# A change to a kernel

A Trainium2 kernel in raw Bass. Each change is traced through the code before it is run; then its result is given, and at the end why.

## The inputs

From the reference program:

~~~python
kernel_name = 'mk_adaln_ffn_d2_seqx_r8_31f2a5'
~~~

The reference program's inputs, by name, type and shape:

~~~text
x: float32 [4, 256, 256]
fside_BxSxS_0: float32 [4, 256, 256]
cond_512: float32 [4, 64]
L0_cond_w: float32 [256]
L0_cond_u: float32 [256]
L0_ffn_ln_w: float32 [256]
L0_ffn_ff_ln_w: float32 [256]
L0_ffn_wq: float32 [256, 2048]
L0_ffn_wk: float32 [256, 512]
L0_ffn_wv: float32 [256, 512]
L0_ffn_wo: float32 [2048, 256]
L0_ffn_gate_w: float32 [256, 8]
L0_ffn_w1: float32 [8, 256, 896]
L0_ffn_w3: float32 [8, 256, 896]
L0_ffn_w2: float32 [8, 896, 256]
L1_cond_w: float32 [256]
L1_cond_u: float32 [256]
L1_ffn_w_gate: float32 [704, 256]
L1_ffn_w_up: float32 [704, 256]
L1_ffn_w_down: float32 [256, 704]
L1_ffn_up_reorder_index: int32 [256]
L1_ffn_down_reorder_index: int32 [704]
~~~

## The kernel

This version passes the check below. Parts that the changes do not touch are left out, as marked.

~~~python
import numpy as np
import concourse.bass as bass
from concourse import mybir
from contextlib import ExitStack
F32 = mybir.dt.float32
F16 = mybir.dt.float16
I32 = mybir.dt.int32
U32 = mybir.dt.uint32
ALU = mybir.AluOpType
ACT = mybir.ActivationFunctionType
AX = mybir.AxisListType
P = 128
B, S, D = 4, 256, 256
TT = S // P
NT = B * TT
C = D // P
H, KVH, HD = 16, 4, 128
# ... lines 18 to 24 left out
INTER = 704
IQ = 88
NI = INTER // IQ
IH = INTER // 2
WS = 64.0
EPS = 1e-5
QKV = (H + 2 * KVH) * HD
PAIR = 2 * S
# ... lines 33 to 38 stand in the diff
MAGIC = 1.5 * 2.0 ** 20
FP8_LEAST = 2.0 ** -6
GROUPS = ((0, 1), (1, 1), (2, 2), (4, 2), (6, 2))
def constants():
# ... lines 43 to 46 left out
    rope = np.stack([np.concatenate([cos, cos]), np.concatenate([-sin, sin])], 1) / WS
    diag = np.where(np.arange(P)[None, :] > np.arange(P)[:, None], -1e38, 0.0)
    mask = np.concatenate([diag, np.zeros((P, P)), diag], 1)
    before = (np.arange(P)[:, None] < np.arange(P)[None, :]).astype(np.float32)
# ... lines 51 to 56 left out
def build(nc, t, out):
    ctx = ExitStack()
    with ctx:
        def sb(name, shape, dt=F32):
            return ctx.enter_context(nc.sbuf_tensor(name, shape, dt))
        def sem(name):
            return ctx.enter_context(nc.semaphore(name))
        def cut(region, offset, count, dt=F32):
            v = region[:, offset:offset + count]
            return v if dt == F32 else v.bitcast(dt)
        CN = P + BLK + P + P + NE + MT + P + NT + 2 * S
        con = sb("con", [P, CN])
        ident = con[:, 0:P]
        mask = con[:, P:P + BLK]
        before = con[:, P + BLK:2 * P + BLK]
# ... lines 72 to 80 left out
        rope_sin = con[:, o + S:o + 2 * S]
        stage_words = C * QKV
        wreg = sb("wreg", [P, RING * WEXP + 512])
        stage = cut(wreg, 0, stage_words).rearrange("p (c n) -> p c n", c=C)
        stage_wo = cut(wreg, 0, H * D).rearrange("p (h n) -> p h n", h=H)
        qkv16 = cut(wreg, stage_words, C * QKV, F16).rearrange("p (s c n) -> p s c n", s=2, c=C)
        wo16 = cut(wreg, 2 * stage_words, H * D, F16).rearrange("p (s h n) -> p s h n", s=2, h=H)
        breg = sb("breg", [P, 3 * 2 * PAIR + 2 * 4 * BLK])
        t1, t2, qr = (cut(breg, k * 2 * PAIR, 2 * PAIR).rearrange("p (k n) -> p k n", k=2) for k in range(3))
        pr = cut(breg, 6 * PAIR, 4 * BLK).rearrange("p (k b n) -> p k b n", k=2, b=2)
        pT = cut(breg, 6 * PAIR + 4 * BLK, 4 * BLK, F16).rearrange("p (k s b n) -> p k s b n", k=2, s=2, b=2)
        areg = sb("areg", [P, 4096 + 4096 + 2048 + 8192])
# ... lines 93 to 102 stand in the diff
        def recurrence_buffers(base):
            return (two_rows(base, 2), two_rows(base + 2048, 2), two_rows(base + 4096), two_rows(base + 5120),
# ... lines 105 to 110 stand in the diff
        hh = cut(areg, 1920, FF)
        hhT = cut(areg, 2816, FF, F16).rearrange("p (s c n) -> p s c n", s=2, c=FC)
# ... lines 113 to 128 left out
        x0 = sb("x0", [P, NT, D])
# ... lines 130 to 132 left out
        wln = sb("wln", [P, C])
# ... lines 134 to 136 left out
        tf = sb("tf", [P, 6, B])
        dec = sb("dec", [P, 2, 2, C])
        decay = sb("decay", [P, 2, C, B])
# ... lines 140 to 148 left out
        hot_tile = cut(breg, 4096, NT * MT, F16).rearrange("p (k n) -> p k n", n=MT)
        rows = cut(breg, 0, 2048)
# ... lines 151 to 157 stand in the diff
        winv = sb("winv", [P, NI])
        wscale = sb("wscale", [P, 3, NI])
        didx = sb("didx", [IQ, NI], I32)
        pb2 = ctx.enter_context(nc.psum_tensor("pb2", [P, 2, 512], F32))
        pb = [pb2[:, i, :] for i in range(2)]
        sc2 = ctx.enter_context(nc.psum_tensor("sc2", [P, 2, 512], F32))
        pt2 = ctx.enter_context(nc.psum_tensor("pt2", [P, 2, 512], F32))
        po = ctx.enter_context(nc.psum_tensor("po", [P, 512], F32))
        pw = ctx.enter_context(nc.psum_tensor("pw", [P, 512], F32))
# ... lines 167 to 190 left out
        scale_dram = nc.dram_tensor("scale_dram", (2 * INTER + D,), F32).ap()
        ys_dram = nc.dram_tensor("ys_dram", (SLOTS, D), F32).ap()
# ... lines 193 to 198 stand in the diff
            "score_done max_done exp_done recip_done norm_done pT_done pThi_done pTlo_done "
            "av_done ohi_done olo_done zeros_ready wo_step wo_done x1a_done "
# ... lines 201 to 209 left out
        s_x = [sem(f"x_in{b}") for b in range(B)]
# ... lines 211 to 216 left out
        def tokens(a, b):
            return a[b].rearrange("(i p) d -> p i d", p=P)
# ... lines 219 to 233 left out
        def _(sp):
# ... lines 235 to 241 left out
            with nc.allow_non_contiguous_dma(reason="short vectors, one element a partition"):
                sp.dma_start(wln[:, :], t["L0_ffn_ln_w"].rearrange("(c p) -> p c", p=P)).then_inc(s["norm_in"], 16)
# ... lines 244 to 249 left out
            for b in range(B):
                sp.dma_start(x_in[:, b].rearrange("p (i d) -> p i d", i=TT), tokens(t["x"], b)).then_inc(s_x[b], 16)
            at = 0
# ... lines 253 to 261 stand in the diff
                sp.wait_ge(s["h2_ready"], i + 1)
                sp.dma_start(h2_dram[i * P:(i + 1) * P, :], h2[:, i, :]).then_inc(s["h2_out"], 16)
            sp.wait_ge(s["wo_done"], 2)
            load_expert(sp, 1)
            load_expert(sp, 2)
            sp.wait_ge(s["tmap_ready"], 1)
            for e in range(NE):
                if e >= RING:
                    last = sp.value_load(endi[0:1, e - RING:e - RING + 1], min_val=1, max_val=MT + 1)
                    sp.wait_ge(s["down_done"], last)
                    load_expert(sp, e)
                sp.wait_ge(s_w[e % RING], 48 * (e // RING + 1))
                sp.sem_inc(s["w_ready"], 1)
            for i in range(NT):
                sp.wait_ge(s["yo_ready"], i + 1)
                sp.dma_start(out.rearrange("b s d -> (b s) d")[i * P:(i + 1) * P, :], yo[:, i % 2]).then_inc(s_o[i % 2], 16)
# ... lines 278 to 285 stand in the diff
            x_slot = {4: piece(weight, 0, 0, 1), 5: piece(weight, 0, 1, 1), 7: piece(ratio, 0, 0), 10: piece(weight, 1, 0, 1),
                      11: piece(weight, 1, 1, 1), 13: piece(ratio, 1, 0), 16: piece(ratio, 2, 0), 19: piece(down, 0, 1),
                      20: piece(down, 1, 1)}
            y_slot = {3: piece(weight, 0, 0, 0), 4: piece(weight, 0, 1, 0), 7: piece(ratio, 0, 1), 9: piece(weight, 1, 0, 0),
                      10: piece(weight, 1, 1, 0), 13: piece(ratio, 1, 1), 16: piece(ratio, 2, 1), 18: piece(down, 0, 0),
# ... lines 291 to 300 stand in the diff
            for b in range(B):
                pe.wait_ge(s_f[b], 16)
# ... lines 303 to 309 left out
            def keep_clock(bank, count):
                for _ in range(count):
                    nc.tensor.matmul(bank.rearrange("p (a n) -> p a n", a=4), zeros[:, :],
# ... lines 313 to 320 stand in the diff
                                                   cond_buf[0][4][:, c * S + i * P:c * S + (i + 1) * P], ident)
# ... lines 322 to 337 stand in the diff
                    last = nc.tensor.matmul(bank, w(a), m(b), start=first and k == 0, stop=final and k == 2)
                return last
            def proj(n, bank, col, pair):
                for c in range(C):
                    last = split_products(bank[:, :], lambda a: qkv16[:, a, c, col:col + HD],
                                          lambda a: hT[:, a, c, pair * PAIR:(pair + 1) * PAIR], c == 0, c == C - 1)
                last.then_inc(s["proj_done"], 1)
            pe.wait_ge(s["zeros_ready"], 2)
# ... lines 346 to 371 stand in the diff
                        o, w = (0, P) if qb == 0 else (P, 2 * P)
                        last = nc.tensor.matmul(sc2[:, b, o:o + w], qr[:, buf, b * S + qb * P:b * S + (qb + 1) * P],
                                                kT[:, kv, pair * PAIR + b * S:pair * PAIR + b * S + w],
                                                start=True, stop=True)
                last.then_inc(s["score_done"], 1)
            def prob_transposes(u, buf):
                pe.wait_ge(s["norm_done"], u + 1)
                if u >= 1:
                    pe.wait_ge(s["pTlo_done"], u)
                for b in range(2):
                    for k in range(3):
                        last = nc.tensor.transpose(pt2[:, b, k * P:(k + 1) * P], pr[:, buf, b, k * P:(k + 1) * P], ident)
                last.then_inc(s["pT_done"], 1)
            def weighted_values(u, buf):
# ... lines 386 to 391 stand in the diff
                        o, w = (0, S) if kb == 0 else (2 * P, P)
                        last = split_products(po[:, b * S + kb * P:b * S + kb * P + w],
# ... lines 394 to 411 left out
            def project_out(u):
# ... lines 413 to 421 left out
                for i in range(4):
                    last = split_products(wo_banks[i // 2][:, i % 2 * D:(i % 2 + 1) * D], lambda a: oT[:, u % 2, a, i * P:(i + 1) * P],
                                          lambda a: wo16[:, a, h, :], False, h == H - 1 and i % 2 == 1)
                last.then_inc(s["wo_step"], 1)
# ... lines 426 to 449 stand in the diff
                    route_transposes(i)
                if i >= 1:
# ... lines 452 to 454 left out
            nc.tensor.matmul(po[:, 256:256 + NT * NE], ones, MK, start=True, stop=True).then_inc(s["rank_done"], 1)
# ... lines 456 to 627 left out
        def _(act):
            links = [0]
            def link(ins):
                links[0] += 1
                ins.then_inc(s["act_link"], 1)
                act.wait_ge(s["act_link"], links[0])
# ... lines 634 to 638 left out
            def exponential_of_keys(n, parity, bufs):
                E = bufs[0][:, parity]
# ... lines 641 to 647 left out
            def exponentials_of_batch(n, parity, bufs):
                exponential_of_keys(n, parity, bufs)
                exponential_of_sums(n, parity, bufs)
# ... lines 651 to 654 left out
            nc.scalar.activation(tf[:, 1, :], tf[:, 0, :], ACT.Exp, scale=-1.0).then_inc(s["tf_exp"], 1)
            link(nc.scalar.activation(dec[:, 0, :, :], wu[:, 0:4:2, :], ACT.Exp))
            nc.scalar.activation(dec[:, 1, :, :], dec[:, 0, :, :], ACT.Exp, scale=-1.0).then_inc(s["dec_exp"], 1)
# ... lines 658 to 660 left out
            exponentials_of_batch(1, 1, cond_buf[0])
# ... lines 662 to 678 stand in the diff
                act.wait_ge(s["rstd_ready"], b + 1)
                if b >= 1:
                    act.wait_ge(s["hTp_done"], b)
                for i in range(TT):
                    k = b * TT + i
                    last = nc.scalar.activation(xn[:, i * D:(i + 1) * D], x0[:, k, :], ACT.Copy, scale=ssq[:, 2, k:k + 1])
                last.then_inc(s["xn_ready"], 1)
            def hidden_high(b):
                act.wait_ge(s["hTp_done"], b + 1)
                for c in range(C):
# ... lines 689 to 705 stand in the diff
                if n >= 2:
                    act.wait_ge(s["radd_done"], n - 1)
                nc.scalar.copy(t2[0:HH, parity, :], bank[HH:HD, :])
                nc.scalar.copy(t2[HH:HD, parity, :], bank[0:HH, :]).then_inc(s["swap_done"], 1)
            def exponentials(u, parity):
# ... lines 711 to 719 left out
            def pT_high(u, parity):
                act.wait_ge(s["pT_done"], u + 1)
                if u >= 2:
                    act.wait_ge(s["av_done"], u - 1)
                nc.scalar.copy(pT[:, parity, 0], pt2[:, :, 0:BLK]).then_inc(s["pThi_done"], 1)
            def o_high(u):
                act.wait_ge(s["av_done"], u + 1)
# ... lines 727 to 736 stand in the diff
                nc.scalar.activation(wo16[:, 0, hs], stage_wo[:, hs], ACT.Copy, scale=WS).then_inc(s["wohi_done"], 1)
# ... lines 738 to 756 stand in the diff
                act.wait_ge(s["h2T_done"], i + 1)
                if i >= 2:
                    act.wait_ge(s["gate_tile"], i - 1)
                nc.scalar.copy(h2T[:, i % 2, :], pb[i % 2][:, 0:D]).then_inc(s["h2T_copied"], 1)
# ... lines 761 to 916 left out
        def _(dve):
            links = [0]
            V = nc.vector
            def link(ins):
                links[0] += 1
                ins.then_inc(s["dve_link"], 1)
                dve.wait_ge(s["dve_link"], links[0])
            def clamp_keys(b):
                dve.wait_ge(s["fT_copied"], b + 1)
                if b >= 2:
                    dve.wait_ge(s["u_used"], b - 1)
                V.tensor_scalar(cond_buf[0][0][:, b % 2, 1, :], fT[:, b, :], 30.0, None, ALU.min).then_inc(s["kmin_ready"], 1)
# ... lines 929 to 943 left out
            def scans(E, fwd, bwd, decay_of):
                for c in range(C):
                    a = decay_of(c).to_broadcast([P, S])
                    for k in range(2):
# ... lines 948 to 950 left out
                        last = V.tensor_tensor_scan(out=bwd[:, k, c * S:(c + 1) * S][:, ::-1], data0=a, data1=src[:, ::-1],
                                                    initial=0.0, op0=ALU.mult, op1=ALU.add)
                return last
            def mixing_ratio(b):
                E2, U2, fwd, bwd, rat = cond_buf[0]
# ... lines 956 to 959 left out
                V.tensor_tensor(fwd[:, :, :], fwd[:, :, :], U2[:, b % 2], ALU.add).then_inc(s["u_used"], 1)
# ... lines 961 to 967 left out
            def first_input(b):
                dve.wait_ge(s["sg_exp"], b + 1)
                dve.wait_ge(s["rat_done"], b + 1)
                V.tensor_tensor(x0[:, TT * b:TT * (b + 1), :].rearrange("p i n -> p (i n)"), sc2[:, b % 2, :], sg[:, b, :], ALU.mult)\
                    .then_inc(s["x0_ready"], 1)
            def hidden_low(b):
                dve.wait_ge(s["hi_done"], b + 1)
                if b == 0:
                    dve.wait_ge(s["norm_in"], 48)
                for c in range(C):
# ... lines 978 to 991 stand in the diff
                if w == 2:
                    return stage[:, c, h0 * HD + q:h1 * HD:2].rearrange("p (h i) -> p h i", i=HD // 2)
                return qkv16[:, w, c, h0 * HD:h1 * HD].rearrange("p (h q i) -> p h q i", q=2, i=HD // 2)[:, :, q, :]
            def low_lanes(c, q, h0, h1):
                return V.scalar_tensor_tensor(lanes(1, c, q, h0, h1), lanes(2, c, q, h0, h1), WS, lanes(0, c, q, h0, h1),
                                              ALU.mult, ALU.subtract)
            for c in range(C):
                for q in range(2):
# ... lines 1000 to 1006 stand in the diff
                    dve.wait_ge(s["radd_done"], n - 1)
# ... lines 1008 to 1032 stand in the diff
                dve.wait_ge(s["recip_done"], u + 1)
                inverse = sums[:, parity, 1, :].rearrange("p (b q) -> p b q", b=2)
# ... lines 1035 to 1039 left out
            def row_max(u, parity):
                dve.wait_ge(s["score_done"], u + 1)
# ... lines 1042 to 1044 left out
                for b in range(2):
                    for qb in range(2):
                        o, w = (0, P) if qb == 0 else (P, 2 * P)
                        k = 2 * b + qb
                        last = V.tensor_tensor_reduce(out=pr[:, parity, b, o:o + w], in0=sc2[:, b, o:o + w], in1=mask[:, o:o + w],
                                                      scale=-SCALE, scalar=3e38, op0=ALU.add, op1=ALU.min,
                                                      accum_out=mx[:, parity, k:k + 1])
                last.then_inc(s["max_done"], 1)
            def pT_low(u, parity):
                dve.wait_ge(s["pThi_done"], u + 1)
                V.tensor_tensor(pT[:, parity, 1], pt2[:, :, 0:BLK], pT[:, parity, 0], ALU.subtract).then_inc(s["pTlo_done"], 1)
            def o_low(u):
                dve.wait_ge(s["ohi_done"], u + 1)
                V.tensor_tensor(oT[:, u % 2, 1, :], po[:, :], oT[:, u % 2, 0, :], ALU.subtract).then_inc(s["olo_done"], 1)
            def residual(pair, k):
                dve.wait_ge(s["wo_done"], pair + 1)
                rows = x0[:, 4 * pair + 2 * k:4 * pair + 2 * k + 2, :].rearrange("p i n -> p (i n)")
                V.scalar_tensor_tensor(rows, wo_banks[k][:, :], 1.0 / (WS * WS), rows, ALU.mult, ALU.add).then_inc(s["x1a_done"], 1)
            def wo_low(u):
                hs = slice(u * 4, u * 4 + 4)
                dve.wait_ge(s["wohi_done"], u + 1)
                V.scalar_tensor_tensor(wo16[:, 1, hs], stage_wo[:, hs], WS, wo16[:, 0, hs], ALU.mult, ALU.subtract).then_inc(s["wolo_done"], 1)
            def second_norm(i):
# ... lines 1068 to 1091 stand in the diff
            for i in range(4, NT):
                second_norm(i)
# ... lines 1094 to 1191 left out
                def add():
                    link(V.tensor_tensor(fwd[:, :, :], fwd[:, :, :], bwd[:, :, :], ALU.add))
                    V.tensor_tensor(fwd[:, :, :], fwd[:, :, :], U2[:, parity], ALU.add).then_inc(s["u_used"], 1)
                    dve.wait_ge(s["u_used"], n + 1)
                    link(V.tensor_scalar(fwd[:, 1, :], fwd[:, 1, :], 1e-8, None, ALU.max))
                def invert(c):
                    return V.reciprocal(bwd[:, 1, c * S:(c + 1) * S], fwd[:, 1, c * S:(c + 1) * S])
                def divide():
                    link(invert(1))
                    dve.wait_ge(s["rat_done"], n)
                    V.scalar_tensor_tensor(rat, fwd[:, 0, :], tf[:, 5, b:b + 1], bwd[:, 1, :], ALU.mult, ALU.mult)\
                        .then_inc(s["ratT_ready"], 1)
# ... lines 1204 to 1216 left out
                def divide():
                    link(V.tensor_tensor(r3, r3, wi.rearrange("p (k a) -> p k a", a=1).to_broadcast([q, k, n]), ALU.mult))
# ... lines 1219 to 1359 left out
        def _(pool):
            G = nc.gpsimd
            links = [0]
            def link(ins):
                links[0] += 1
                ins.then_inc(s["pool_link"], 1)
                pool.wait_ge(s["pool_link"], links[0])
# ... lines 1367 to 1372 left out
            def recurrence_inputs(l, b):
                n = l * B + b
                E, U = cond_buf[l][0][:, b % 2], cond_buf[l][1][:, b % 2]
# ... lines 1376 to 1381 left out
                    G.tensor_tensor(E[:, 0, :], E[:, 1, :], fT[:, b, :], ALU.mult).then_inc(s["e_ready"], 1)
# ... lines 1383 to 1389 left out
                if l == 1:
                    G.tensor_tensor(E[:, 0, :], E[:, 1, :], fT[:, b, :], ALU.mult)
# ... lines 1392 to 1423 stand in the diff
            def gather_rows(name):
                for c in range(NI):
# ... lines 1426 to 1438 left out
            def send_scales(m):
                q, k, at = (IQ, NI, m * INTER) if m < 2 else (P, C, 2 * INTER)
# ... lines 1441 to 1463 left out
            def fold_scales(m):
                G.tensor_tensor(fold[m], q1w[:, m], srow[:, m * INTER:(m + 1) * INTER].rearrange("p (a n) -> p a n", a=1)
                                .to_broadcast([P, C, INTER]), ALU.mult).then_inc(s["fold_ready"], 1)
            pool.wait_ge(s["scale_out"], 32)
# ... lines 1468 to 1473 stand in the diff
            gather_tiles(19, 20)
            pool.wait_ge(s["rq_ready"], 3)
# ... lines 1476 to 1516 left out
~~~

## The check

Each version is built for the chip and then run in the instruction-level simulator with its race detector on. The run must end, and the outputs must be finite and agree with the reference within bounds. A version can fail by a data race, a semaphore race, a deadlock, NaN or inf, wrong values, a read of memory that it has not written, or a refusal by the build. The simulator fills memory that was never written with NaN and refuses most reads of bytes that still belong to an earlier tile.

## Change 1, to the kernel above

~~~diff
--- before.py
+++ after.py
@@ -33,6 +33,15 @@
 KU = 2 * KVH
 QU = 2 * H
 LAG = 6
+FIRST = 2
+HEADS = tuple([("q", u) for u in range(14)] + [("k", 4), ("q", 14), ("k", 5), ("q", 15), ("k", 6), ("k", 7)] + [("q", u) for u in range(16, QU)])
+STEP_OF = {u: t for t, (kind, u) in enumerate(HEADS) if kind == "q"}
+UNIT_AT = {t: u for u, t in STEP_OF.items()}
+STEPS = len(HEADS) + LAG
+TURN = STEP_OF[H - 1] + LAG + 1
+RATIO_AT = {4: (2, 0), 5: (2, 1), 8: (3, 0), 9: (3, 1)}
+HIDDEN_AT = {8: (2, 0), 9: (2, 1), 12: (3, 0), 13: (3, 1)}
+OUT_WEIGHTS_AT = {5: 0, 8: 1, 11: 2, 14: 3}
 SCALE = float(HD) ** -0.5
 BLK = 3 * P
 FP8_MAX = 448.0
@@ -93,10 +102,8 @@
         kT = cut(areg, 0, 4096).rearrange("p (h n) -> p h n", h=KVH)
         v16 = cut(areg, 4096, 4096, F16).rearrange("p (s i n) -> p s i n", s=2, i=NT)
         hT = cut(areg, 8192, 2048, F16).rearrange("p (s c n) -> p s c n", s=2, c=C)
-        oT = cut(areg, 10240, 1024, F16).rearrange("p (k s n) -> p k s n", k=2, s=2)
+        oT = cut(areg, 16896, 1024, F16).rearrange("p (k s n) -> p k s n", k=2, s=2)
         f_tok = cut(areg, 0, 2048).rearrange("p (b i n) -> p b i n", b=B, i=TT)
-        xn = cut(areg, 2048, 512)
-        sg = cut(areg, 2560, 2048).rearrange("p (b n) -> p b n", b=B)
         def two_rows(offset, sets=1):
             v = cut(areg, offset, sets * 1024)
             return v.rearrange("p (q k n) -> p q k n", q=sets, k=2) if sets > 1 else v.rearrange("p (k n) -> p k n", k=2)
@@ -105,6 +112,10 @@
                     cut(areg, base + 6144, 512))
         cond_buf = (recurrence_buffers(10240), recurrence_buffers(6912))
         x_in = sb("x_in", [P, B, TT * D])
+        sg = x_in
+        w_up = sb("w_up", [P, C * INTER])
+        xn = cut(w_up, 0, 512)
+        square = cut(w_up, 512, TT * D).rearrange("p (i n) -> p i n", i=TT)
         xs = [cut(areg, at, D) for at in (0, D, 13568, 13568 + D)]
         xsT = cut(areg, 512, 2 * D).rearrange("p (k n) -> p k n", k=2)
         silu_out = cut(areg, 1024, FF)
@@ -151,7 +162,6 @@
         grid = cut(breg, 2048, 2048)
         rq = cut(breg, 4096, 1024, F16)
         fold = [cut(breg, m * 2048, C * INTER).rearrange("p (c n) -> p c n", c=C) for m in range(2)]
-        w_up = sb("w_up", [P, C * INTER])
         w_fold = [cut(region, 0, C * INTER, F16).rearrange("p (s c n) -> p s c n", s=2, c=C)
                   for region in (x_in.rearrange("p b n -> p (b n)"), w_up)]
         wmax = sb("wmax", [P, NI])
@@ -193,6 +203,7 @@
         names = (
             "ident_in con_in par_in norm_in qkv_in wo_in didx_in rows_in h2_out scale_out scale_in "
             "act_link dve_link pool_link dve_paused "
+            "rath_done x0h_ready hTh_done hih_done hloh_done "
             "fT_done fT_copied kmin_ready ek_ready e_ready tfsum tf_exp dec_exp sg_exp ku_ready uexp_ready u_ready u_used "
             "ratT_ready rat_done x0_ready ssq_ready rstd_ready xn_ready hTp_done hi_done hlo_done "
             "qkvhi_done qkvlo_done wohi_done wolo_done proj_done rope_done swap_done sin_done radd_done v_done vhi_done vlo_done "
@@ -253,9 +264,12 @@
             for n, w in (("L0_ffn_wq", H * HD), ("L0_ffn_wk", KVH * HD), ("L0_ffn_wv", KVH * HD)):
                 sp.dma_start(stage[:, :, at:at + w], t[n].rearrange("(c p) n -> p c n", p=P)).then_inc(s["qkv_in"], 16)
                 at += w
-            sp.wait_ge(s["qkvhi_done"], 1)
-            sp.wait_ge(s["qkvlo_done"], 2)
+            sp.wait_ge(s["qkvhi_done"], 2)
+            sp.wait_ge(s["qkvlo_done"], 5)
             sp.dma_start(stage_wo, t["L0_ffn_wo"].rearrange("(h p) n -> p h n", p=P)).then_inc(s["wo_in"], 16)
+            sp.wait_ge(s["x0_ready"], B)
+            for b in range(B):
+                sp.dma_start(x_in[:, b].rearrange("p (i d) -> p i d", i=TT), tokens(t["x"], b)).then_inc(s_x[b], 16)
             sp.wait_ge(s["wolo_done"], 4)
             load_expert(sp, 0)
             for i in range(NT):
@@ -278,8 +292,8 @@
             for k in range(2):
                 sp.wait_ge(s_o[k], 16 * NT // 2)
         def attention_steps(step):
-            for u in range(QU + LAG):
-                step(u, u % 2)
+            for at in range(STEPS):
+                step(at)
         def side_pieces(ratio, weight, down):
             def piece(f, *a):
                 return lambda bank: f(*a, bank)
@@ -291,10 +305,12 @@
                       19: piece(down, 1, 0), 22: piece(ratio, 3, 1)}
             return x_slot, y_slot
         wo_banks = (pb[1], pw)
-        def query_bank(u):
-            return pb[u % 2] if u < LAG else pb[0]
-        def within(u, lag):
-            return lag <= u < QU + lag
+        def head_bank(r):
+            return pb[r % 2] if r < KVH + LAG else pb[0]
+        def unit_at(at, lag):
+            return UNIT_AT.get(at - lag)
+        def head_at(at):
+            return HEADS[at] if at < len(HEADS) else (None, None)
         @block.tensor
         def _(pe):
             pe.wait_ge(s["ident_in"], 16)
@@ -313,8 +329,6 @@
                                      zeros.rearrange("p (a n) -> p a n", a=1).to_broadcast([P, 4, P]), start=True, stop=True)
             def ratio_transposes(n):
                 pe.wait_ge(s["ratT_ready"], n + 1)
-                if n >= 2:
-                    pe.wait_ge(s["x0_ready"], n - 1)
                 for i in range(TT):
                     for c in range(C):
                         last = nc.tensor.transpose(sc2[:, n % 2, i * D + c * P:i * D + (c + 1) * P],
@@ -322,16 +336,30 @@
                 last.then_inc(s["rat_done"], 1)
             def hidden_transposes(b):
                 pe.wait_ge(s["xn_ready"], b + 1)
-                if b >= 2:
-                    pe.wait_ge(s["hlo_done"], b - 1)
                 for c in range(C):
                     for i in range(TT):
                         last = nc.tensor.transpose(pt2[:, b % 2, c * S + i * P:c * S + (i + 1) * P],
                                                    xn[:, i * D + c * P:i * D + (c + 1) * P], ident)
                 last.then_inc(s["hTp_done"], 1)
-            for b in range(B):
+            for b in range(FIRST):
                 ratio_transposes(b)
                 hidden_transposes(b)
+            def ratio_half(b, i):
+                pe.wait_ge(s["ratT_ready"], b + 1)
+                pe.wait_ge(s["x0_ready"], b)
+                if i == 1:
+                    pe.wait_ge(s["x0h_ready"], b - FIRST + 1)
+                for c in range(C):
+                    last = nc.tensor.transpose(sc2[:, c, BLK:BLK + P], cond_buf[0][4][:, c * S + i * P:c * S + (i + 1) * P], ident)
+                last.then_inc(s["rath_done" if i == 0 else "rat_done"], 1)
+            def hidden_half(b, i):
+                pe.wait_ge(s["xn_ready"], b + 1)
+                pe.wait_ge(s["hlo_done"], b)
+                if i == 1:
+                    pe.wait_ge(s["hloh_done"], b - FIRST + 1)
+                for c in range(C):
+                    last = nc.tensor.transpose(pt2[:, c, BLK:BLK + P], xn[:, i * D + c * P:i * D + (c + 1) * P], ident)
+                last.then_inc(s["hTh_done" if i == 0 else "hTp_done"], 1)
             def split_products(bank, w, m, first=True, final=True):
                 order = ((0, 0), (0, 1), (1, 0))
                 for k, (a, b) in enumerate(order):
@@ -346,26 +374,29 @@
             keep_clock(po[:, :], 12)
             pe.wait_ge(s["con_in"], 16)
             pe.wait_ge(s["norm_in"], 48)
-            pe.wait_ge(s["hlo_done"], B)
-            pe.wait_ge(s["hi_done"], B)
+            pe.wait_ge(s["hlo_done"], FIRST)
+            pe.wait_ge(s["hi_done"], FIRST)
             pe.wait_ge(s["qkvhi_done"], 1)
             pe.wait_ge(s["qkvlo_done"], 1)
             pe.wait_ge(s["fT_copied"], B)
-            for n in range(KU):
+            def value_products(n, bank):
+                for c in range(C):
+                    last = split_products(bank[:, :], lambda a: hT[:, a, c, n * P:(n + 1) * P],
+                                          lambda a: qkv16[:, a, c, (H + KVH) * HD:QKV], c == 0, c == C - 1)
+                last.then_inc(s["v_done"], 1)
+            for n in range(KVH):
                 if n >= 2:
                     pe.wait_ge(s["swap_done"], n - 1)
-                proj(n, pb[n % 2], H * HD + (n % KVH) * HD, n // KVH)
+                proj(n, pb[n % 2], H * HD + n * HD, 0)
                 if n >= 2:
                     pe.wait_ge(s["vlo_done"], n - 1)
-                for c in range(C):
-                    last = split_products((po, pw)[n % 2][:, :], lambda a: hT[:, a, c, n * P:(n + 1) * P],
-                                          lambda a: qkv16[:, a, c, (H + KVH) * HD:QKV], c == 0, c == C - 1)
-                last.then_inc(s["v_done"], 1)
-            pe.wait_ge(s["qkvlo_done"], 2)
+                value_products(n, (po, pw)[n % 2])
             def scores(u, buf):
-                pe.wait_ge(s["radd_done"], KU + u + 1)
+                pe.wait_ge(s["radd_done"], KVH + STEP_OF[u] + 1)
                 if u >= 1:
                     pe.wait_ge(s["max_done"], u)
+                else:
+                    pe.wait_ge(s["x0_ready"], FIRST)
                 kv, pair = (u % H) // (H // KVH), u // H
                 for b in range(2):
                     for qb in range(2):
@@ -386,6 +417,8 @@
                 pe.wait_ge(s["pTlo_done"], u + 1)
                 if u >= 1:
                     pe.wait_ge(s["olo_done"], u)
+                if u == H:
+                    pe.wait_ge(s["vlo_done"], NT)
                 kv, pair = (u % H) // (H // KVH), u // H
                 for b in range(2):
                     for kb in range(2):
@@ -426,24 +459,47 @@
                 if h == H - 1:
                     pe.wait_ge(s["wo_step"], u + 1)
                     pe.sem_inc(s["wo_done"], 1)
-            def step(u, parity):
-                if within(u, 0):
-                    pe.wait_ge(s["swap_done"], KU + u - 1 if u < LAG else KU + u)
-                    proj(None, query_bank(u), (u % H) * HD, u // H)
-                if u == 1:
-                    pe.wait_ge(s["vlo_done"], NT)
-                if u in (1, 2):
+            def head(at):
+                kind, n = head_at(at)
+                r = KVH + at
+                pe.wait_ge(s["swap_done"], r - 1 if r < KVH + LAG else r)
+                if at >= 1 and head_at(at - 1)[0] == "k":
+                    pe.wait_ge(s["vlo_done"], head_at(at - 1)[1] + 1)
+                if kind == "k":
+                    pe.wait_ge(s["hlo_done"], B)
+                    pe.wait_ge(s["hi_done"], B)
+                    proj(None, head_bank(r), H * HD + (n - KVH) * HD, 1)
+                else:
+                    if n < H and n % 4 == 0:
+                        pe.wait_ge(s["qkvlo_done"], 2 + n // 4)
+                    proj(None, head_bank(r), (n % H) * HD, n // H)
+            def step(at):
+                kind, n = head_at(at)
+                if kind:
+                    head(at)
+                if at == 1:
+                    pe.wait_ge(s["vlo_done"], KVH)
+                if at in (1, 2):
                     keep_clock(pw[:, :], 4)
-                if within(u, 2):
-                    scores(u - 2, parity)
-                if within(u, 4):
-                    prob_transposes(u - 4, parity)
-                if within(u, 5):
-                    weighted_values(u - 5, 1 - parity)
-                if within(u, 6):
-                    project_out(u - 6)
-            pe.wait_ge(s["zeros_ready"], 2)
-            pe.wait_ge(s["x0_ready"], B)
+                u = unit_at(at, 2)
+                if u is not None:
+                    scores(u, u % 2)
+                if at in RATIO_AT:
+                    ratio_half(*RATIO_AT[at])
+                u = unit_at(at, 4)
+                if u is not None:
+                    prob_transposes(u, u % 2)
+                if at in HIDDEN_AT:
+                    hidden_half(*HIDDEN_AT[at])
+                u = unit_at(at, 5)
+                if u is not None:
+                    weighted_values(u, u % 2)
+                u = unit_at(at, 6)
+                if u is not None:
+                    project_out(u)
+                if kind == "k":
+                    pe.wait_ge(s["swap_done"], KVH + at + 1)
+                    value_products(n, pb[0])
             attention_steps(step)
             for i in range(NT + 1):
                 if i < NT:
@@ -662,17 +718,17 @@
             for b in range(B):
                 act.wait_ge(s_x[b], 16)
                 nc.scalar.activation(sg[:, b, :], x_in[:, b, :], ACT.Sigmoid).then_inc(s["sg_exp"], 1)
-            def split_high():
-                act.wait_ge(s["qkv_in"], 48)
+            def split_high(h0, h1):
                 for c in range(C):
                     for q in range(2):
-                        nc.scalar.activation(qkv16[:, 0, c, 0:20 * HD].rearrange("p (h q i) -> p h q i", q=2, i=HD // 2)[:, :, q, :],
-                                             stage[:, c, q:20 * HD:2].rearrange("p (h i) -> p h i", i=HD // 2), ACT.Copy, scale=WS)
-                nc.scalar.activation(qkv16[:, 0, :, 20 * HD:], stage[:, :, 20 * HD:], ACT.Copy, scale=WS).then_inc(s["qkvhi_done"], 1)
+                        last = nc.scalar.activation(
+                            qkv16[:, 0, c, h0 * HD:h1 * HD].rearrange("p (h q i) -> p h q i", q=2, i=HD // 2)[:, :, q, :],
+                            stage[:, c, h0 * HD + q:h1 * HD:2].rearrange("p (h i) -> p h i", i=HD // 2), ACT.Copy, scale=WS)
+                return last
             def squares(b):
                 act.wait_ge(s["x0_ready"], b + 1)
                 for i in range(TT):
-                    last = nc.scalar.activation(t1[:, b % 2, i * D:(i + 1) * D], x0[:, b * TT + i, :], ACT.Square,
+                    last = nc.scalar.activation(square[:, i, :], x0[:, b * TT + i, :], ACT.Square,
                                                 accum_out=ssq[:, 0, b * TT + i:b * TT + i + 1])
                 last.then_inc(s["ssq_ready"], 1)
             def normalise_rows(b):
@@ -689,17 +745,25 @@
                     last = nc.scalar.activation(hT[:, 0, c, b * S:(b + 1) * S], pt2[:, b % 2, c * S:(c + 1) * S],
                                                 ACT.Copy, scale=wln[:, c:c + 1])
                 last.then_inc(s["hi_done"], 1)
+            def hidden_high_half(b, i):
+                act.wait_ge(s["hTh_done" if i == 0 else "hTp_done"], b - FIRST + 1 if i == 0 else b + 1)
+                for c in range(C):
+                    last = nc.scalar.activation(hT[:, 0, c, b * S + i * P:b * S + (i + 1) * P], pt2[:, c, BLK:BLK + P],
+                                                ACT.Copy, scale=wln[:, c:c + 1])
+                last.then_inc(s["hih_done" if i == 0 else "hi_done"], 1)
+            act.wait_ge(s["qkv_in"], 48)
+            split_high(H, H + KVH)
+            nc.scalar.activation(qkv16[:, 0, :, 20 * HD:], stage[:, :, 20 * HD:], ACT.Copy, scale=WS).then_inc(s["qkvhi_done"], 1)
+            split_high(0, H).then_inc(s["qkvhi_done"], 1)
             act.wait_ge(s["norm_in"], 48)
-            for b in range(B):
-                squares(b)
-                if b >= 1:
-                    hidden_high(b - 1)
-                normalise_rows(b)
-                if b + 2 < B:
-                    exponentials_of_batch(b + 2, b % 2, cond_buf[0])
-                if b == 1:
-                    split_high()
-            hidden_high(B - 1)
+            squares(0)
+            normalise_rows(0)
+            exponentials_of_batch(2, 0, cond_buf[0])
+            hidden_high(0)
+            squares(1)
+            normalise_rows(1)
+            hidden_high(1)
+            exponentials_of_batch(3, 1, cond_buf[0])
             HH = HD // 2
             def swap_halves(n, bank, parity):
                 act.wait_ge(s["rope_done"], n + 1)
@@ -727,10 +791,12 @@
                 if u >= 2:
                     act.wait_ge(s["wo_step"], u - 1)
                 nc.scalar.copy(oT[:, u % 2, 0, :], po[:, :]).then_inc(s["ohi_done"], 1)
-            for n in range(KU):
+            def value_high(n, bank):
+                act.wait_ge(s["v_done"], n + 1)
+                nc.scalar.copy(v16[:, 0, n, :], bank[:, :]).then_inc(s["vhi_done"], 1)
+            for n in range(KVH):
                 swap_halves(n, pb[n % 2], n % 2)
-                act.wait_ge(s["v_done"], n + 1)
-                nc.scalar.copy(v16[:, 0, n, :], (po, pw)[n % 2][:, :]).then_inc(s["vhi_done"], 1)
+                value_high(n, (po, pw)[n % 2])
             def wo_high(u):
                 hs = slice(u * 4, u * 4 + 4)
                 act.wait_ge(s["wo_in"], 16)
@@ -738,19 +804,31 @@
             def squares_of_tile(i):
                 act.wait_ge(s["x1a_done"], i // 2 + 1)
                 nc.scalar.activation(h2[:, i, :], x0[:, i, :], ACT.Square, accum_out=ssq[:, 0, i:i + 1]).then_inc(s["ssq2_ready"], 1)
-            def step(u, parity):
-                if within(u, 3):
-                    exponentials(u - 3, 1 - parity)
-                if within(u, 4):
-                    pT_high(u - 4, parity)
-                if within(u, 0):
-                    swap_halves(KU + u, query_bank(u), parity)
-                if within(u, 5):
-                    o_high(u - 5)
-                if u < 4:
-                    wo_high(u)
-                if H + LAG + 1 <= u < H + LAG + 5:
-                    squares_of_tile(u - H - LAG - 1)
+            def step(at):
+                kind, n = head_at(at)
+                u = unit_at(at, 3)
+                if u is not None:
+                    exponentials(u, u % 2)
+                u = unit_at(at, 4)
+                if u is not None:
+                    pT_high(u, u % 2)
+                if at in HIDDEN_AT:
+                    hidden_high_half(*HIDDEN_AT[at])
+                if kind:
+                    swap_halves(KVH + at, head_bank(KVH + at), at % 2)
+                u = unit_at(at, 5)
+                if u is not None:
+                    o_high(u)
+                if at in OUT_WEIGHTS_AT:
+                    wo_high(OUT_WEIGHTS_AT[at])
+                if kind == "k":
+                    value_high(n, pb[0])
+                if at in (6, 10):
+                    squares((at - 6) // 4 + FIRST)
+                if at in (7, 11):
+                    normalise_rows((at - 7) // 4 + FIRST)
+                if TURN + 1 <= at < TURN + 5:
+                    squares_of_tile(at - TURN - 1)
             attention_steps(step)
             act.wait_ge(s["olo_done"], QU)
             def copy_h2T(i):
@@ -978,14 +1056,55 @@
                     last = V.scalar_tensor_tensor(hT[:, 1, c, b * S:(b + 1) * S], pt2[:, b % 2, c * S:(c + 1) * S], wln[:, c:c + 1],
                                                   hT[:, 0, c, b * S:(b + 1) * S], ALU.mult, ALU.subtract)
                 last.then_inc(s["hlo_done"], 1)
-            for b in range(B):
-                mixing_ratio(b)
-                if b + 2 < B:
-                    clamp_keys(b + 2)
-                if b >= 2:
-                    hidden_low(b - 2)
-                first_input(b)
-            hidden_low(B - 2)
+            def first_half(b, i):
+                dve.wait_ge(s["sg_exp"], b + 1)
+                dve.wait_ge(s["rath_done" if i == 0 else "rat_done"], b - FIRST + 1 if i == 0 else b + 1)
+                V.tensor_tensor(x0[:, TT * b + i, :].rearrange("p (c n) -> p c n", c=C), sc2[:, :, BLK:BLK + P],
+                                sg[:, b, i * D:(i + 1) * D].rearrange("p (c n) -> p c n", c=C), ALU.mult)\
+                    .then_inc(s["x0h_ready" if i == 0 else "x0_ready"], 1)
+            def hidden_low_half(b, i):
+                dve.wait_ge(s["hih_done" if i == 0 else "hi_done"], b - FIRST + 1 if i == 0 else b + 1)
+                cols = slice(b * S + i * P, b * S + (i + 1) * P)
+                for c in range(C):
+                    last = V.scalar_tensor_tensor(hT[:, 1, c, cols], pt2[:, c, BLK:BLK + P], wln[:, c:c + 1], hT[:, 0, c, cols],
+                                                  ALU.mult, ALU.subtract)
+                last.then_inc(s["hloh_done" if i == 0 else "hlo_done"], 1)
+            def first_recurrence_pieces(b):
+                E2, U2, fwd, bwd, rat = cond_buf[0]
+                def scan_pair(c, k):
+                    a = decay[:, 0, c, b:b + 1].to_broadcast([P, S])
+                    cols = slice(c * S, (c + 1) * S)
+                    if (c, k) == (0, 0):
+                        dve.wait_ge(s["e_ready"], b + 1)
+                    src = E2[:, b % 2, k, cols]
+                    V.tensor_tensor_scan(out=fwd[:, k, cols], data0=a, data1=src, initial=0.0, op0=ALU.mult, op1=ALU.add)
+                    last = V.tensor_tensor_scan(out=bwd[:, k, cols][:, ::-1], data0=a, data1=src[:, ::-1], initial=0.0,
+                                                op0=ALU.mult, op1=ALU.add)
+                    if (c, k) == (1, 1):
+                        link(last)
+                def add():
+                    link(V.tensor_tensor(fwd[:, :, :], fwd[:, :, :], bwd[:, :, :], ALU.add))
+                def add_bonus():
+                    dve.wait_ge(s["u_ready"], b + 1)
+                    V.tensor_tensor(fwd[:, :, :], fwd[:, :, :], U2[:, b % 2], ALU.add).then_inc(s["u_used"], 1)
+                    dve.wait_ge(s["u_used"], b + 1)
+                    link(V.tensor_scalar(fwd[:, 1, :], fwd[:, 1, :], 1e-8, None, ALU.max))
+                def invert(c):
+                    return V.reciprocal(bwd[:, 1, c * S:(c + 1) * S], fwd[:, 1, c * S:(c + 1) * S])
+                def divide():
+                    link(invert(1))
+                    dve.wait_ge(s["rat_done"], b)
+                    V.scalar_tensor_tensor(rat, fwd[:, 0, :], tf[:, 5, b:b + 1], bwd[:, 1, :], ALU.mult, ALU.mult)\
+                        .then_inc(s["ratT_ready"], 1)
+                return [lambda: scan_pair(0, 0), lambda: scan_pair(0, 1), lambda: scan_pair(1, 0), lambda: scan_pair(1, 1),
+                        add, add_bonus, lambda: invert(0), divide]
+            mixing_ratio(0)
+            clamp_keys(2)
+            first_input(0)
+            mixing_ratio(1)
+            clamp_keys(3)
+            first_input(1)
+            hidden_low(0)
             dve.wait_ge(s["con_in"], 16)
             dve.wait_ge(s["qkvhi_done"], 1)
             def lanes(w, c, q, h0, h1):
@@ -1000,7 +1119,15 @@
                     low_lanes(c, q, H, H + KVH)
             V.scalar_tensor_tensor(qkv16[:, 1, :, (H + KVH) * HD:], stage[:, :, (H + KVH) * HD:], WS, qkv16[:, 0, :, (H + KVH) * HD:],
                                    ALU.mult, ALU.subtract).then_inc(s["qkvlo_done"], 1)
-            hidden_low(B - 1)
+            def query_low(g):
+                if g == 0:
+                    dve.wait_ge(s["qkvhi_done"], 2)
+                for c in range(C):
+                    for q in range(2):
+                        last = low_lanes(c, q, 4 * g, 4 * g + 4)
+                last.then_inc(s["qkvlo_done"], 1)
+            query_low(0)
+            hidden_low(1)
             def rope(n, bank, parity):
                 dve.wait_ge(s["proj_done"], n + 1)
                 if n >= 2:
@@ -1008,25 +1135,18 @@
                 V.tensor_tensor(t1[:, parity, :].rearrange("p (b n) -> p b n", b=2), bank[:, :].rearrange("p (b n) -> p b n", b=2),
                                 rope_cos.rearrange("p (a n) -> p a n", a=1).to_broadcast([P, 2, S]), ALU.mult)\
                     .then_inc(s["rope_done"], 1)
-            def batches_of(x):
-                return x.rearrange("p (b n) -> p b n", b=2)
-            def times_sin(n):
-                dve.wait_ge(s["swap_done"], n + 1)
-                V.tensor_tensor(batches_of(t2[:, n % 2, :]), batches_of(t2[:, n % 2, :]),
-                                rope_sin.rearrange("p (a n) -> p a n", a=1).to_broadcast([P, 2, S]), ALU.mult).then_inc(s["sin_done"], 1)
-            def v_low(i):
+            def v_low(i, bank):
                 dve.wait_ge(s["vhi_done"], i + 1)
-                V.tensor_tensor(v16[:, 1, i, :], (po, pw)[i % 2][:, :], v16[:, 0, i, :], ALU.subtract).then_inc(s["vlo_done"], 1)
-            for n in range(KU + 1):
-                if n < KU:
+                V.tensor_tensor(v16[:, 1, i, :], bank[:, :], v16[:, 0, i, :], ALU.subtract).then_inc(s["vlo_done"], 1)
+            p2, p3 = (first_recurrence_pieces(b) for b in (2, 3))
+            for n in range(KVH + 1):
+                if n < KVH:
                     rope(n, pb[n % 2], n % 2)
+                    p2[n]()
                 if n >= 1:
-                    times_sin(n - 1)
-                    v_low(n - 1)
-                if n < 2 * C:
-                    last = low_lanes(n // 2, n % 2, 0, H)
-                    if n == 2 * C - 1:
-                        last.then_inc(s["qkvlo_done"], 1)
+                    v_low(n - 1, (po, pw)[(n - 1) % 2])
+            beside = {0: (lambda: query_low(1), p2[4]), 1: (lambda: query_low(2), p2[5]), 2: (lambda: query_low(3), p2[6]), 3: (p2[7],),
+                      4: (p3[0], p3[1]), 5: (p3[2], p3[3]), 6: (p3[4], p3[5]), 7: (p3[6], p3[7])}
             def normalise(u, parity):
                 dve.wait_ge(s["exp_done"], u + 1)
                 V.reciprocal(sums[:, parity, 1, :], sums[:, parity, 0, :]).then_inc(s["recip_done"], 1)
@@ -1068,24 +1188,37 @@
                 dve.wait_ge(s["rstd2_ready"], i // 2 + 1)
                 V.scalar_tensor_tensor(h2[:, i, :], x0[:, i, :], ssq[:, 2, i:i + 1], ffln[:, :], ALU.mult, ALU.mult)\
                     .then_inc(s["h2_ready"], 1)
-            def step(u, parity):
-                if within(u, 0):
-                    rope(KU + u, query_bank(u), parity)
-                if u == H + LAG:
+            def step(at):
+                kind, n = head_at(at)
+                if kind:
+                    rope(KVH + at, head_bank(KVH + at), at % 2)
+                if at == TURN:
                     residual(0, 0)
                     residual(0, 1)
-                if within(u, 3):
-                    normalise(u - 3, 1 - parity)
-                if within(u, 2):
-                    row_max(u - 2, parity)
-                if within(u, 4):
-                    pT_low(u - 4, parity)
-                if within(u, 5):
-                    o_low(u - 5)
-                if u < 4:
-                    wo_low(u)
-                if H + LAG + 3 <= u < H + LAG + 7:
-                    second_norm(u - H - LAG - 3)
+                u = unit_at(at, 3)
+                if u is not None:
+                    normalise(u, u % 2)
+                u = unit_at(at, 2)
+                if u is not None:
+                    row_max(u, u % 2)
+                if at in RATIO_AT:
+                    first_half(*RATIO_AT[at])
+                u = unit_at(at, 4)
+                if u is not None:
+                    pT_low(u, u % 2)
+                if at in HIDDEN_AT:
+                    hidden_low_half(*HIDDEN_AT[at])
+                u = unit_at(at, 5)
+                if u is not None:
+                    o_low(u)
+                if at in OUT_WEIGHTS_AT:
+                    wo_low(OUT_WEIGHTS_AT[at])
+                if kind == "k":
+                    v_low(n, pb[0])
+                for piece in beside.get(at, ()):
+                    piece()
+                if TURN + 3 <= at < TURN + 7:
+                    second_norm(at - TURN - 3)
             attention_steps(step)
             residual(1, 0)
             residual(1, 1)
@@ -1392,32 +1525,42 @@
                 link(G.tensor_tensor(U[:, 0, :], U[:, 1, :], fT[:, b, :], ALU.mult))
                 G.tensor_tensor(U, U, E, ALU.subtract).then_inc(s["u_ready"], 1)
             recurrence_inputs(0, 0)
-            for b in range(B):
-                if b + 1 < B:
-                    recurrence_inputs(0, b + 1)
+            recurrence_inputs(0, 1)
+            def first_rstd(b):
                 pool.wait_ge(s["ssq_ready"], b + 1)
                 rstd(TT * b, TT, s["rstd_ready"])
+            first_rstd(0)
+            recurrence_inputs(0, 2)
+            first_rstd(1)
+            recurrence_inputs(0, 3)
             def rotated(n, parity, dst):
                 pool.wait_ge(s["sin_done"], n + 1)
                 G.tensor_tensor(dst, t1[:, parity, :], t2[:, parity, :], ALU.add).then_inc(s["radd_done"], 1)
-            def rope_sum(n, parity):
+            def rope_sum(n, parity, dst, u=None):
                 pool.wait_ge(s["swap_done"], n + 1)
                 G.tensor_tensor(t2[:, parity, :].rearrange("p (b n) -> p b n", b=2), t2[:, parity, :].rearrange("p (b n) -> p b n", b=2),
                                 rope_sin.rearrange("p (a n) -> p a n", a=1).to_broadcast([P, 2, S]), ALU.mult).then_inc(s["sin_done"], 1)
-                if n >= KU + 2:
-                    pool.wait_ge(s["score_done"], n - KU - 1)
-                rotated(n, parity, qr[:, parity, :])
+                if u is not None and u >= 2:
+                    pool.wait_ge(s["score_done"], u - 1)
+                rotated(n, parity, dst)
+            def keys_of(n):
+                return kT[:, n % KVH, n // KVH * PAIR:(n // KVH + 1) * PAIR]
             pool.wait_ge(s["con_in"], 16)
-            for n in range(KU):
-                rotated(n, n % 2, kT[:, n % KVH, n // KVH * PAIR:(n // KVH + 1) * PAIR])
+            for n in range(KVH):
+                rope_sum(n, n % 2, keys_of(n))
             def second_rstd(i):
                 pool.wait_ge(s["ssq2_ready"], i + 2)
                 rstd(i, 2, s["rstd2_ready"])
-            def step(u, parity):
-                if within(u, 0):
-                    rope_sum(KU + u, parity)
-                if u in (H + LAG + 2, H + LAG + 4):
-                    second_rstd(u - H - LAG - 2)
+            def step(at):
+                kind, n = head_at(at)
+                if kind == "q":
+                    rope_sum(KVH + at, at % 2, qr[:, n % 2, :], n)
+                elif kind == "k":
+                    rope_sum(KVH + at, at % 2, keys_of(n))
+                if at in (6, 10):
+                    first_rstd((at - 6) // 4 + FIRST)
+                if at in (TURN + 2, TURN + 4):
+                    second_rstd(at - TURN - 2)
             attention_steps(step)
             pool.wait_ge(s["av_done"], QU)
             pool.wait_ge(s["didx_in"], 16)
@@ -1468,6 +1611,7 @@
             load_scales(0, 2 * INTER)
             gather_tiles(18)
             for b in range(B):
+                pool.wait_ge(s_x[b], 32)
                 last = G.tensor_tensor(x0[:, TT * b:TT * (b + 1), :].rearrange("p i n -> p (i n)"),
                                        x0[:, TT * b:TT * (b + 1), :].rearrange("p i n -> p (i n)"), x_in[:, b, :], ALU.add)
             last.then_inc(s["xsum_ready"], 1)
~~~

### Trace

1. The diff, in order.
- Constants: `HEADS` interleaves k4..k7 with the queries.
- Buffers: `oT` moves to areg 16896; `sg` becomes `x_in`; `xn` and `square` go into `w_up`.
- Names: five semaphores are added.
- SP: `qkvhi_done` 2 and `qkvlo_done` 5 gate `stage_wo`; `x_in` is reloaded.
- PE: batches 2 and 3 are transposed in halves into columns 384..511 of `sc2` and `pt2`; k4..k7 and their values use `pb[0]`.
- ACT: split, squares and copies are reordered.
- DVE: half-batch operations, recurrence pieces and `query_low` are added.
- Pool: `rope_sum` also serves keys, rstd calls move, and `s_x` 32 is awaited.

2. Schedule numbers. q0..q13 take steps 0..13. Then k4=14, q14=15, k5=16, q15=17, k6=18, k7=19, and q16..q31 take 20..35. `STEPS` is 42 and `TURN` is 17+6+1 = 24. q15 is projected out at step 23, before `residual(0, 0)` at 24; q16 reaches `project_out` at 26. Scores of q16 run at 22, after k7 at 19, and wait for radd 4+20+1 = 25. The order is consistent.

3. Does `oT` overlap live bytes? `cond_buf[0]` starts at 10240 and its last buffer ends at 10240+6144+512 = 16896. `oT` takes 16896..17920 of 18432 words. It must be outside that range, since the recurrence now runs inside attention, and it is.

4. Is `x_in` overwritten too early? ACT turns it into sigmoids in place after `s_x[b]` 16. SP reloads after `sp.wait_ge(s["x0_ready"], B)`. The i=0 half read of `sg` increments `x0h_ready`, PE waits for that before half 1, and half 1 leads to `x0_ready`. Every sigmoid read therefore precedes the reload, and Pool reads the fresh data after 32.

5. Single `square` and `xn`: `squares(1)` follows `normalise_rows(0)`, whose `rstd_ready` wait descends from `ssq_ready` 1. For b=3, `normalise_rows` at step 11 waits for `hTp_done` 3, raised by `hidden_half(2, 1)` at step 9. Both reuses are ordered. The later writes of `w_up`, as `w_fold[1]`, are in lines left out.

6. Can the recurrence pieces block? p2[0..3] run beside key heads 0..3, and p2[7] at DVE step 3 raises `ratT_ready` to 3 for PE step 4. p3[7] at step 7 waits for `rat_done` 3, which `ratio_half(2, 1)` raises at step 5. `x0_ready` becomes 3 at step 5, `squares(2)` and its rstd run at 6, `normalise_rows(2)` at 7, and `hidden_half(2, 0)` at 8. Batch 3 follows four steps later, so its `hlo_done` 4 comes at step 13, before k4 at 14. No cycle appears. `invert(0)` precedes `link(invert(1))`, and the two write different columns.

7. Head banks: r=9 (step 5) uses `pb[1]`; step 6 waits for `swap_done` 10 before `project_out(0)` writes `pb[1]`. At a key step PE waits for `swap_done` KVH+at+1 before values enter `pb[0]`; the next head waits for `vlo_done` n+1. At k4 that is 19, then 5. Banks are handed over correctly.

8. Weight split: `qkvlo_done` is 1 after keys and values, 2 after `query_low(0)`, and 3, 4, 5 at steps 0, 1, 2. Heads 0, 4, 8, 12 wait for 2..5. `wo_high` and `wo_low` move to steps 5, 8, 11, 14, group g serving heads 4g.., first projected at steps 6, 10, 14 and 20. The wait inside `project_out` on `wolo_done` is left out, so whether it takes a per-group value cannot be settled here.

9. Does `ratio_half` share a bank with an unfinished reader? PE step 4 runs `scores(2)`, whose `last.then_inc(s["score_done"], 1)` gives 3. Then `ratio_half(2, 0)` waits for `ratT_ready` 3 and `x0_ready` 2, both raised by DVE before its step 4, and writes `sc2[:, c, BLK:BLK + P]`. DVE step 4 runs `row_max(2)` once `score_done` is 3 and reads `sc2[:, b, o:o + w]`, columns 0..383. Columns are disjoint, but each `sc2[:, c]` is 512 fp32, one 2 KiB bank. The transposes write both banks on all four quadrants while DVE reads them. On PE, `max_done` 3 is awaited only by `scores(3)`, at step 5. Nothing orders the write against the read.

10. Does disjointness of columns excuse it? The Trainium skill's PSUM page says two engines on one bank × quadrant at once collide even at disjoint columns, and that the guard must be by bank rather than by address. The hardware raises an error and neither arbitrates nor stalls. Disjoint columns close nothing.

11. The same in `pt2`. At step 8 PE runs `prob_transposes(4)`, raising `pT_done` to 5, then `hidden_half(2, 0)` with waits `xn_ready` 3 and `hlo_done` 2 only, writing `pt2[:, c, BLK:BLK + P]`. ACT `pT_high(4)` starts on `pT_done` 5 and reads `pt2[:, :, 0:BLK]`. The wait for `pTlo_done` 5 comes in `prob_transposes(5)`, a step later. Also, ACT may enter `hidden_high_half(2, 0)` while DVE `pT_low(4)` reads the same banks after `pThi_done` 5: a read against a read on one bank, also unordered.

12. Did the old prologue have this overlap? It used `sc2[:, n % 2]` and `pt2[:, b % 2]` before attention, and attention was held behind `x0_ready` B. Also, `swap_halves` waits for `rope_done`, and both only read the head's bank; the wait keeps ACT and DVE apart in one bank. `ratio_half` and `hidden_half` have no such wait for the attention reads of their own step.

13. Accumulation bits: transposes into `sc2` and `pt2` clear bits, but neither bank holds an open multi-matmul sum, since scores are single start/stop matmuls. Values stay unaffected by this.

14. Weighing. Buffer moves, counts and step order hold. The unguarded place met first is `ratio_half(2, 0)` against `row_max(2)` at step 4, then `hidden_half(2, 0)` against `pT_high(4)` at step 8. The forecast is a PSUM bank conflict reported as a race. It rests on the check judging PSUM by bank; if bytes alone were compared, these accesses would be disjoint and the version would likely pass. The hidden `wolo_done` wait is a lesser, unseen risk.

Verdict before the run: it fails with a data race (chance of passing: 37 in 100).

### Result

The version failed with a data race.

~~~text
PsumBankConflict: PSUM bank conflict (core 0): PE WRITE(sc2) and the earlier DVE READ(sc2) both use PSUM bank 2, partitions 0-31, and nothing orders them: the earlier instruction is DVE instruction #126 and engine PE is only synchronized with DVE instructions through #125.
Prior Instruction I-7065 : DVE TensorTensor wait:S[rath_done]>=1 out=[dt.float32@x0_set+1024:[[2048, 128], [1, 256]]] in=[dt.float32@sc2_set+384:[[1024, 128], [512, 2], [1, 128]], dt.float32@x_in_set+1024:[[2048, 128], [1, 256]]] op=AluOpType.mult  update:S[x0h_ready]++1
Current Instruction I-406 :  PE Matmult wait:S[max_done]>=3 out=[dt.float32@sc2_set:[[1024, 128], [1, 128]]] in=[dt.float32@areg_set:[[18432, 128], [1, 128]], dt.float32@breg_set+2560:[[6144, 128], [1, 128]]] start_tensor_calc=True stop_tensor_calc=True tile_size=(128, 128) tile_position=(0, 0) 
~~~

## Trying a fix

PE's write is the first matmul of `scores(3)` at step 5, waiting on `max_done` 3. DVE #126 is `first_half(2, 0)`: it reads `sc2` from column 384 and raises `x0h_ready`. `row_max(2)` raised `max_done` just before it, so PE knows DVE only through #125. The added `first_half` read set this off; PE awaits `x0h_ready` only in `ratio_half(2, 1)`, after `scores(3)`. Scores following steps 4, 5, 8 and 9 must await the half's read. `row_max` of step 9 is likely held by a left-out wait; an explicit DVE wait makes it certain. `pt2` has the same slip: `hidden_half` must await `pTlo_done` of its step, which also separates ACT from DVE, and the next `prob_transposes` must await `hloh_done` or `hlo_done`.

~~~diff
--- before.py
+++ after.py
@@ -482,4 +482,7 @@
                 if at in (1, 2):
                     keep_clock(pw[:, :], 4)
+                if at - 1 in RATIO_AT:
+                    b, i = RATIO_AT[at - 1]
+                    pe.wait_ge(s["x0h_ready" if i == 0 else "x0_ready"], b - FIRST + 1 if i == 0 else b + 1)
                 u = unit_at(at, 2)
                 if u is not None:
@@ -487,8 +490,12 @@
                 if at in RATIO_AT:
                     ratio_half(*RATIO_AT[at])
+                if at - 1 in HIDDEN_AT:
+                    b, i = HIDDEN_AT[at - 1]
+                    pe.wait_ge(s["hloh_done" if i == 0 else "hlo_done"], b - FIRST + 1 if i == 0 else b + 1)
                 u = unit_at(at, 4)
                 if u is not None:
                     prob_transposes(u, u % 2)
                 if at in HIDDEN_AT:
+                    pe.wait_ge(s["pTlo_done"], u + 1)
                     hidden_half(*HIDDEN_AT[at])
                 u = unit_at(at, 5)
@@ -1201,4 +1208,7 @@
                 u = unit_at(at, 2)
                 if u is not None:
+                    if at in RATIO_AT:
+                        b, i = RATIO_AT[at]
+                        dve.wait_ge(s["rath_done" if i == 0 else "rat_done"], b - FIRST + 1 if i == 0 else b + 1)
                     row_max(u, u % 2)
                 if at in RATIO_AT:
~~~

Each half's write and reads now stand wholly before or after the attention accesses of the same banks. The counts awaited are x0h 1, x0 3, x0h 2, x0 4, and likewise for the hidden halves. `hidden_half` waits for `pT_low` of its own step, whose inputs PE issued earlier, so no cycle appears. The remaining risk is a left-out wait, above all `wolo_done` in `project_out`, or a later conflict that this one hid. A pass is more likely than not. Chance of passing: 75 in 100.

The patched version passed the check.

The pass confirms that the waits close the reported pair without a deadlock, `wolo_done` included. It does not prove any hunk alone, and the patched version was not run on a chip. This cures the fault. It ends the overlap of `hidden_half` with `pT_high` and `pT_low`, which was itself an unordered use of the same two banks. The DVE wait may repeat a left-out one, as the try allows. "only in `ratio_half(2, 1)`" is too narrow: `ratio_half(3, 1)` awaits `x0h_ready` too.

## Why change 1 failed

The Trainium skill's PSUM page asks for guards by bank × quadrant, not by address. Before the change, attention waited for `x0_ready` B and `hlo_done` B, so no batch half was read while scores were written.

A chip is exposed too: the page reports error 1004 and mostly wrong read data when a TensorE write and a VectorE read overlap in time in one bank × quadrant, even at disjoint columns. This kernel on a chip: not run.

The trace in hindsight. The forecast was right. Steps 9 and 10 decided it, but by a neighbouring pair: step 9 set `ratio_half(2, 0)` against `row_max(2)`, while the message pairs `first_half(2, 0)` with `scores(3)`. Step 9 quoted the `max_done` 3 wait without seeing that `first_half` comes after that increment.

Step 8, "first projected at steps 6, 10, 14 and 20": head 12 is projected at 12+6 = 18.

Step 14, "The unguarded place met first", names step 9's pair again; the place that the check met first is `scores(3)` at step 5 against `first_half(2, 0)`.

The result settles step 14's doubt: the check judges PSUM by bank. The pairs of steps 9 and 11 are unordered in the printed lines but unreported. PE had only reached step 5, so the run says nothing of step 11's pairs, which lie at step 8. A left-out wait in `row_max` likely orders step 9's pair, and the patched version orders both explicitly. Step 8 left `wolo_done` open on unseen lines; the pass shows that it does not block.

To carry over. When spare columns of a PSUM bank are given to a second job, check each access of that job, its reader included, against the accesses that other engines make for the first job in the same bank and quadrants, those before it and those after it. For each pair, see whether the later access waits for an increment raised by the earlier one, or by something ordered after it.
